# A change to a kernel

A Trainium2 kernel in raw Bass. Each change is traced through the code before it is run; then its result is given, and at the end why.

## The inputs

From the reference program:

~~~python
kernel_name = 'mk_flamingo_gated_d2_seqx_r4_65f1d5'
~~~

The reference program's inputs, by name, type and shape:

~~~text
x: float32 [16, 256, 256]
ctx_2048: float32 [16, 256, 512]
mask_BxS2_if0: int32 [16, 256]
g_xattn: float32 [2]
g_ffn: float32 [2]
L0_xattn_Wq: float32 [256, 1024]
L0_xattn_Wkv: float32 [512, 2048]
L0_xattn_null_kv: float32 [2, 64]
L0_xattn_Wout: float32 [1024, 256]
L0_xattn_ln_scale: float32 [256]
L0_xattn_ln_bias: float32 [256]
L0_ffn_w1: float32 [1024, 256]
L0_ffn_b1: float32 [1024]
L0_ffn_w2: float32 [256, 1024]
L0_ffn_b2: float32 [256]
L1_xattn_W_in: float32 [256, 256]
L1_xattn_b_in: float32 [256]
L1_xattn_g_res: float32 [256]
L1_xattn_g_init: float32 [512]
L1_ffn_router_scale: float32 [256]
L1_ffn_router_w: float32 [256, 8]
L1_ffn_gating_w: float32 [8, 2, 512, 256]
L1_ffn_linear_w: float32 [8, 512, 256]
L1_ffn_per_expert_scale: float32 [8]
~~~

## The kernel

This version passes the check below. Parts that the changes do not touch are left out, as marked.

~~~python
import numpy as np
import concourse.bass as bass
from concourse import mybir
from contextlib import ExitStack
FP32 = mybir.dt.float32
FP16 = mybir.dt.float16
FP8 = mybir.dt.float8e4
I32 = mybir.dt.int32
U32 = mybir.dt.uint32
ALU = mybir.AluOpType
ACT = mybir.ActivationFunctionType
AX = mybir.AxisListType
P = 128
NB, NTOK, D = 16, 256, 256
CTX = 512
HEADS, DH = 16, 64
INNER = HEADS * DH
HID0 = 4 * D
E, HID, TOPK = 8, 512, 2
TT = NTOK // P
CHUNKS = 12
KD, KC, KF, KH0 = D // P, CTX // P, INNER // P, HID0 // P
PAIRS = HEADS // 2
NTOKENS = NB * NTOK
WS = 64.0
# ... lines 26 to 29 left out
EXPERT_ROWS = NTOKENS
N_TILES = NTOKENS * TOPK // P + E
TABLE_COLS = ((E - 1) * EXPERT_ROWS + N_TILES * P + P - 1) // P
# ... lines 33 to 39 stand in the diff
         ("k", True, PRE), ("w2", False, POST),
         ("k", True, PRE), ("v", True, PRE),
         ("xhT", True, POST), ("v", True, PRE), ("win", False, POST),
# ... lines 43 to 48 stand in the diff
        self.half, self.par = half, par
    @property
    def n(self):
        return self.half * 2 + self.par
    def shift(self, k):
        return Batch(self.half + (self.par + k) // 2, (self.par + k) % 2)
class WorkBanks:
# ... lines 56 to 58 left out
        self.full = [list(c) for c in self.count]
# ... lines 60 to 62 left out
    def units(self, parts, base):
        at, local, pos = {}, [[0] * NWORK, [0] * NWORK], 0
        for name, halved, part in UNITS:
# ... lines 66 to 84 left out
        self.full = self.count
# ... lines 86 to 98 left out
def at_least(eng, sem, value):
    if not (isinstance(value, int) and value <= 0):
        eng.wait_ge(sem, value)
def pick(view, n):
    if isinstance(n, int):
        return view[n]
    one = view[bass.ds(n, 1)]
    return one.rearrange("o p a b -> (o p) a b") if len(one.shape) == 4 else one.rearrange("o p a -> (o p) a")
def pick1(i):
# ... lines 108 to 114 stand in the diff
    with es:
        phase = [es]
        def sb(name, shape, dt=FP32):
            return phase[-1].enter_context(nc.sbuf_tensor(name, shape, dt))
        def sem(name):
            return es.enter_context(nc.semaphore(name))
# ... lines 121 to 132 left out
        before = sb("before", [P, P], FP16)
# ... lines 134 to 154 left out
        Wqh, Wql = sb("Wqh", [P, KD, INNER], FP16), sb("Wql", [P, KD, INNER], FP16)
        Wkh, Wkl = sb("Wkh", [P, KC, 2 * INNER], FP16), sb("Wkl", [P, KC, 2 * INNER], FP16)
        Woh, Wol = sb("Woh", [P, KF, D], FP16), sb("Wol", [P, KF, D], FP16)
        W1h, W1l = sb("W1h", [P, KD, HID0], FP16), sb("W1l", [P, KD, HID0], FP16)
# ... lines 159 to 165 stand in the diff
        sc_b = sb("sc_b", [P, D])
        bi_b = sb("bi_b", [P, D])
        bin_b = sb("bin_b", [P, D])
        gi_b = sb("gi_b", [P, D])
        bidx = sb("bidx", [P, 2, NB])
        cx = [sb(f"cx{i}", [P, TT, CTX]) for i in range(2)]
        xl = [sb(f"xl{i}", [P, TT, D]) for i in range(2)]
        o16 = sb("o16", [P, TT, D], FP16)
        tokid = sb("tokid", [P, TT], I32)
        phase.append(ExitStack())
        tri = sb("tri", [P, P])
        ones32 = sb("ones32", [P, P])
        nk_b = sb("nk_b", [P, DH])
        nvc = sb("nvc", [P, 1])
# ... lines 180 to 182 left out
        graw = sb("graw", [P, 4])
        lensi = sb("lensi", [NB, NTOK], I32)
# ... lines 185 to 191 stand in the diff
        w2s = sb("w2s", [P, KD, HID0])
        wis = sb("wis", [P, KD, D])
        prodn = sb("prodn", [P, HEADS, DH])
        wn = sb("wn", [P, KD, HEADS])
        stg = [sb(f"stg{n}", [P, 2 * CTX]) for n in range(CHUNKS)]
        phase.pop().close()
        qh = [sb(f"qh{i}", [P, KF, NTOK], FP16) for i in range(2)]
        ql = [sb(f"ql{i}", [P, KF, NTOK], FP16) for i in range(2)]
        kh = [sb(f"kh{i}", [P, KF, NTOK], FP16) for i in range(2)]
        kl = [sb(f"kl{i}", [P, KF, NTOK], FP16) for i in range(2)]
        vh = [sb(f"vh{i}", [P, TT, INNER], FP16) for i in range(2)]
        vl = [sb(f"vl{i}", [P, TT, INNER], FP16) for i in range(2)]
        xres = sb("xres", [P, TT, D])
        xn = sb("xn", [P, TT, D])
# ... lines 206 to 212 stand in the diff
        prob = sb("prob", [P, 2, TT, NTOK])
        mx = sb("mx", [P, 2, TT])
        nm = sb("nm", [P, 2, TT])
        rs = sb("rs", [P, 2, TT])
        d0 = sb("d0", [P, 2, TT])
# ... lines 218 to 225 stand in the diff
        x1 = sb("x1", [P, TT, D])
        x1Th, x1Tl = sb("x1Th", [P, KD, NTOK], FP16), sb("x1Tl", [P, KD, NTOK], FP16)
        hq = sb("hq", [P, KH0, NTOK], FP8)
        x2 = sb("x2", [P, TT, D])
        xh = sb("xh", [P, TT, D])
        xhTh, xhTl = sb("xhTh", [P, KD, NTOK], FP16), sb("xhTl", [P, KD, NTOK], FP16)
        onehot = sb("onehot", [P, 2, NTOK], FP16)
        bnd = sb("bnd", [P, NTOK])
        bcur = sb("bcur", [P, 2, 1])
        bcur2 = sb("bcur2", [P, 2])
# ... lines 236 to 244 stand in the diff
        ve = {n: sb("ve_" + n, [P, TT]) for n in ("ln1", "lno", "ln2", "ln3", "ln4", "ctx")}
        rt = {n: [sb(f"rt_{n}{i}", [P, TT]) for i in range(3)] for n in ("ln3", "ln4")}
# ... lines 247 to 285 left out
        S = [pb("S0"), pb("S1")]
        T = [pb("T0"), pb("T1")]
        O = pb("O")
        W = [pb(f"W{i}") for i in range(NWORK)]
        G0, G1, AP_, XP, Y = S[0], S[1], T[0], T[1], O
        setup_banks = [S[0], S[1], T[0], T[1], O, W[0], W[1], W[2]]
        banks_of = {n + 1: setup_banks[n % 8] for n in range(12)}
        s_w = [sem(f"weights_in{n}") for n in range(CHUNKS)]
# ... lines 294 to 296 left out
        s_made, s_madev = sem("pool_setup"), sem("vector_setup")
        s_pre, s_const = sem("patterns"), sem("constants")
        s_tanh, s_udveg, s_nvsel = sem("gates_tanh"), sem("g_res_scaled"), sem("null_value_rows")
        s_high, s_low = sem("chunk_high"), sem("chunk_low_by_pool")
        s_upe, s_uact, s_udve = sem("setup_tensor"), sem("setup_scalar"), sem("setup_vector")
        s_init = sem("setup_done")
# ... lines 303 to 307 left out
        full = [sem(f"work_full{k}") for k in range(NWORK)]
        half = [sem(f"work_high{k}") for k in range(NWORK)]
        free = [sem(f"work_free{k}") for k in range(NWORK)]
# ... lines 311 to 322 left out
        s_rden = sem("reciprocals")
        s_prob = [sem("prob_normed0"), sem("prob_normed1")]
        s_pT = [sem("probT0"), sem("probT1")]
        s_pTh = [sem("probT_high0"), sem("probT_high1")]
        s_pTl = [sem("probT_low0"), sem("probT_low1")]
# ... lines 328 to 341 stand in the diff
        s_rec = sem("records_ready")
        s_scat = [sem(f"records_out{i}") for i in range(TT * TOPK)]
        s_x3o, s_x4o = sem("x3_out"), sem("x4_out")
# ... lines 345 to 396 left out
        def wait_apart(eng, sem, value):
            if isinstance(value, int):
                at_least(eng, sem, value)
            else:
                value = eng.compute_val(value)
                eng.wait_ge(s_init, 1)
                eng.wait_ge(sem, value)
# ... lines 404 to 413 left out
        def _(sp):
            for n, (src, _, _) in enumerate(chunks):
                dst = stg[n][:, :] if len(src.shape) == 2 else stg[n][:, :].rearrange("p (a b) -> p a b", b=D)
                sp.dma_start(dst, src).then_inc(s_w[n], 16)
# ... lines 418 to 423 left out
            for dst, src in later:
                sp.dma_start(dst, src, allow_slow_non_contiguous=True).then_inc(s_later, 16)
            sp.dma_start(cx[0][:, :, :], ctx_v[0]).then_inc(s_c[0], 16)
# ... lines 427 to 431 left out
            sp.dma_start(x4_d[NTOKENS:ALL_ROWS, :], zrow[:, :]).then_inc(s_x4o, 16)
            sp.wait_ge(s_init, 1)
            work = WorkBanks()
# ... lines 435 to 442 left out
            def rows_out(i, post, work):
                k, nfull, _ = work.at["win"][0]
                wait_apart(sp, free[k], nfull)
                sp.dma_start(pick(acc_v, post.n), x3[:, :, :]).then_inc(s_x3o, 16)
                wait_apart(sp, s_nrm["ln4"], post.n + 1)
                sp.dma_start(pick(x4_v, post.n), x4[:, :, :]).then_inc(s_x4o, 16)
            def step(i, parts):
                work.begin(i.n, parts)
                post, nxt = i.shift(-1), i.shift(2)
                if ATTN in parts and PRE in parts:
                    wait_apart(sp, s_nrm["ln1"], i.n + 1)
                    wait_apart(sp, s_u, i.n + 1)
                if PRE in parts and not (isinstance(i.n, int) and i.n + 2 >= NB):
                    sp.dma_start(xl[nxt.par][:, :, :], pick(x_v, nxt.n)).then_inc(s_x[nxt.par], 16)
                    sp.dma_start(cx[nxt.par][:, :, :], pick(ctx_v, nxt.n)).then_inc(s_c[nxt.par], 16)
# ... lines 458 to 473 left out
                if ATTN in parts:
                    for k, nfull, _ in work.at["gT"]:
                        wait_apart(sp, free[k], nfull)
# ... lines 477 to 484 left out
            sp.wait_ge(s_x4o, 16 * (NB + 1))
# ... lines 486 to 498 left out
        def _(pool):
            made = [0]
            def link(ins):
                made[0] += 1
                ins.then_inc(s_made, 1)
                pool.wait_ge(s_made, made[0])
# ... lines 505 to 522 left out
            link(pool.iota(table_at[:, :], pattern=[[EXPERT_ROWS, E]], base=0, channel_multiplier=0,
                           allow_small_or_imprecise_dtypes=True))
            link(pool.iota(tcol[:, :], pattern=[[1, N_TILES]], base=0, channel_multiplier=0,
# ... lines 526 to 531 stand in the diff
                link(pool.tensor_scalar(stg[n][:, :], stg[n][:, :], WS, None, ALU.mult))
                pool.tensor_tensor(chunks[n][2], stg[n][:, :], chunks[n][1], ALU.subtract).then_inc(s_low, 1)
            pool.wait_ge(s_init, 1)
            own = StepCount(POOL_STEPS)
            work = WorkBanks()
            def step(i, parts):
                own.begin(i.n)
                nxt, post = i.shift(1), i.shift(-1)
                def link(ins):
                    n = own.add()
                    ins.then_inc(s_pool, 1)
                    wait_apart(pool, s_pool, n)
# ... lines 544 to 553 left out
                if PRE in parts:
                    rstd_of("ln1", nxt, 1e-5).then_inc(s_rstd["ln1"], 1)
                if POST in parts:
# ... lines 557 to 562 left out
                    rstd_of("lno", post, 1e-6 * WS * WS).then_inc(s_rstd["lno"], 1)
                if PRE in parts:
                    wait_apart(pool, s_css, nxt.n + 1)
                    link(pool.tensor_scalar(ve["ctx"][:, :], css[:, :], 1.0 / CTX, 1e-5, ALU.mult, ALU.add))
                    pool.tensor_tensor(rc[:, :], ve["ctx"][:, :], neghalf[:, :], ALU.pow).then_inc(s_rstd["ctx"], 1)
                if POST in parts:
# ... lines 569 to 578 left out
                    pool.tensor_scalar(dec[:, :, :], arg[:, :, :], 0.0, None, ALU.min).then_inc(s_argm, 1)
                    link(rstd_of("ln3", post, 1e-5))
                    link(rms_of_normed("ln3", 1e-5))
                    pool.tensor_tensor(s3[:, :], rr["ln3"][:, :], rstd["ln3"][:, :], ALU.mult).then_inc(s_rstd["ln3"], 1)
# ... lines 583 to 591 stand in the diff
                    link(pool.tensor_scalar(lst[:, :, :], lst[:, :, :], WS, None, ALU.mult))
                    link(pool.tensor_copy(lsp[:, 0, :, :], lst[:, :, :]))
                    pool.tensor_tensor(lsp[:, 1, :, :], lst[:, :, :], lsp[:, 0, :, :], ALU.subtract).then_inc(s_lsp, 1)
                if POST in parts:
# ... lines 596 to 602 left out
            wait_apart(pool, s_x4o, 16 * (NB + 1))
# ... lines 604 to 624 left out
        def _(act):
            A = nc.scalar.activation
            for dst, src in small:
                act.dma_start(dst, src, allow_slow_non_contiguous=True).then_inc(s_small, 16)
            def high(n):
                act.wait_ge(s_w[n], 16)
                A(chunks[n][1], stg[n][:, :], ACT.Copy, scale=WS).then_inc(s_high, 1)
            def natural_out(dst, unit, scale=1.0, **form):
                act.wait_ge(s_upe, unit)
                A(dst, banks_of[unit][:, :], ACT.Copy, scale=scale, **form).then_inc(s_uact, 1)
# ... lines 635 to 648 left out
            for n in range(3, len(chunks)):
                high(n)
                if n == len(chunks) - 3:
                    act.wait_ge(s_later, 16 * len(later))
                    A(tg[:, :], graw[:, :], ACT.Tanh).then_inc(s_tanh, 1)
            act.wait_ge(s_init, 1)
            work = WorkBanks()
            def step(i, parts):
                work.begin(i.n, parts)
                nxt, post = i.shift(1), i.shift(-1)
                def one(name, m, dst, scale=1.0):
                    k, nfull, _ = work.at[name][m]
                    act.wait_ge(full[k], nfull)
                    A(dst, W[k][:, :], ACT.Copy, scale=scale).then_inc(half[k], 1)
                def attn_high(m):
                    act.wait_ge(s_pv, i.n * 8 + 2 * m + 2)
                    A(aTh[:, 2 * m:2 * m + 2, :].rearrange("p a b -> p (a b)"), O[:, :], ACT.Copy).then_inc(s_oh, 1)
                def flat(ap):
                    return ap.rearrange("p a b -> p (a b)")
                def prob_high(j):
                    for h in range(2):
                        act.wait_ge(s_pT[h], i.n * 8 + j + 1)
                        at_least(act, s_pv, i.n * 8 + j)
                        A(flat(pTh[:, h, :, :]), T[h][:, :], ACT.Copy).then_inc(s_pTh[h], 1)
                def exps(j):
# ... lines 674 to 681 left out
                    A(p0[:, :, :], d0[:, :, :], ACT.Exp).then_inc(s_p0, 1)
                def norm(j):
                    act.wait_ge(s_rden, i.n * 8 + j + 1)
                    for t in range(TT):
                        ins = A(prob[:, 1, t, :], prob[:, 1, t, :], ACT.Copy, scale=rden[:, 1, t:t + 1])
                    ins.then_inc(s_prob[1], 1)
                def whole(name, dst):
# ... lines 689 to 694 stand in the diff
                    one("k", m, flat(kh[nxt.par][:, 2 * m:2 * m + 2, :]), 1 / WS)
                def v_high(m):
                    one("v", m, vh[nxt.par][:, m // 2, (m % 2) * 512:(m % 2 + 1) * 512], 1 / WS)
                pre, post_, attn = PRE in parts, POST in parts, ATTN in parts
                for j in range(PAIRS):
                    if attn and j:
                        prob_high(j - 1)
                    if j == 1 and pre:
                        one("xT", 0, flat(xTh[:, :, :]))
# ... lines 704 to 710 stand in the diff
                            norm(j)
                    if j == 0:
                        if pre:
                            act.wait_ge(s_c[nxt.par], 16 * (nxt.half + 1))
                            one("ctxT", 0, flat(cTh[:, 0:2, :]))
                            one("ctxT", 1, flat(cTh[:, 2:4, :]))
# ... lines 717 to 731 left out
                    if j == 2:
                        if pre:
                            k_high(1)
                        if attn:
                            norm(j)
                            if post_:
                                k, nfull, _ = work.at["wout"][0]
                                act.wait_ge(full[k], nfull)
# ... lines 740 to 745 left out
                    if j == 3 and post_:
                        for m in range(4):
                            k, nfull, _ = work.at["w1"][m]
                            wait_apart(act, full[k], nfull)
# ... lines 750 to 752 left out
                            ins.then_inc(free[k], 1)
# ... lines 754 to 759 left out
                    if j == 5:
                        if post_:
                            act.wait_ge(s_argm, post.n + 1)
                            A(dec[:, :, :], dec[:, :, :], ACT.Exp, scale=DT).then_inc(s_dec, 1)
# ... lines 764 to 776 left out
                    if j == 7:
# ... lines 778 to 791 left out
                        if post_:
                            act.wait_ge(s_dl, post.n + 1)
                            A(wk[:, :, 1:2], dl[:, :, :], ACT.Exp).then_inc(s_e1, 1)
# ... lines 795 to 798 left out
            def table_in(i, r):
                at = act.value_load(row0[0:1, pick1(i)], min_val=0, max_val=TABLE_ROWS - P)
                act.dma_start(trow[r][:, :], table_d[bass.ds(at, P), :]).then_inc(s_tab[r], 16)
            def x_high(i, r):
                act.wait_ge(s_xp, i + 1)
                A(xgh[r % 2][:, :, :].rearrange("p a b -> p (a b)"), XP[:, 0:D], ACT.Copy).then_inc(s_xgh, 1)
            def tile(i, quarter, r, front, back):
# ... lines 806 to 813 left out
                if back:
                    act.wait_ge(s_ap, i)
                    at_least(act, s_lin, i - 1)
                    A(aH[:, :], AP_[:, :], ACT.Copy).then_inc(s_ah, 1)
                if front:
                    act.wait_ge(s_g0, i + 1)
                    at_least(act, s_act, i)
                    A(gel[:, :], G0[:, :], ACT.Gelu_apprx_tanh, scale=1 / WS).then_inc(s_gel, 1)
# ... lines 822 to 825 left out
        def _(pe):
            M = nc.tensor.matmul
            def mm3(o, lh, ll, rh, rl, start, stop):
                M(o, lh, rh, start=start, stop=False)
                M(o, lh, rl, start=False, stop=False)
                return M(o, ll, rh, start=False, stop=stop)
            def tr(o, src, n=P):
                return nc.tensor.transpose(o, src, ident[0:n, 0:n])
# ... lines 834 to 855 left out
            M(banks_of[8][:, NB:2 * NB], tri[:, :], lensT[:, 1, :], start=False, stop=True).then_inc(s_upe, 1)
# ... lines 857 to 861 left out
            for k in range(KD):
                for c in range(2):
                    ins = tr(banks_of[11][:, k * D + c * P:k * D + (c + 1) * P], wis[:, c, k * P:(k + 1) * P])
            ins.then_inc(s_upe, 1)
            pe.wait_ge(s_udve, 5)
            pe.wait_ge(s_nvsel, 1)
# ... lines 868 to 874 stand in the diff
            work = WorkBanks()
            def step(i, parts):
                work.begin(i.n, parts)
                nxt, post = i.shift(1), i.shift(-1)
                N_, B_ = nxt.par, i.par
                def bank(name, m=0):
                    k, nfull, _ = work.at[name][m]
                    at_least(pe, free[k], nfull - 1)
                    return W[k], full[k]
                def evicted(name, m=0):
                    k, nfull, _ = work.at[name][m]
                    pe.wait_ge(free[k], nfull)
                def scores(j):
                    for h in range(2):
                        at_least(pe, s_exp[h], i.n * 8 + j)
                    for t in range(TT):
                        tok = slice(t * P, (t + 1) * P)
# ... lines 892 to 908 left out
                def values(j):
# ... lines 910 to 914 left out
                    for kt in range(2):
                        for n in range(3):
                            for h in range(2):
                                f = slice((2 * j + h) * DH, (2 * j + h + 1) * DH)
                                lhs = (vl if n == 2 else vh)[B_][:, kt, f]
                                rhs = (pTl if n == 1 else pTh)[:, h, kt, :]
                                ins = M(O[h * DH:(h + 1) * DH, c], lhs, rhs, start=(kt == 0 and n == 0),
                                        stop=(kt == 1 and n == 2))
                    ins.then_inc(s_pv, 1)
# ... lines 924 to 930 stand in the diff
                    o, s = bank("ctxT", m)
                    for k in range(2):
                        for t in range(TT):
                            ins = tr(o[:, k * NTOK + t * P:k * NTOK + (t + 1) * P],
                                     cx[N_][:, t, (2 * m + k) * P:(2 * m + k + 1) * P])
# ... lines 936 to 957 left out
                def v_unit(m):
                    o, s = bank("v", m)
                    tok = slice((m // 2) * P, (m // 2 + 1) * P)
# ... lines 961 to 965 left out
                def s0_unit():
                    o, s = bank("s0")
                    for t in range(TT):
                        tok = slice(t * P, (t + 1) * P)
# ... lines 970 to 973 left out
                def wout_unit():
# ... lines 975 to 977 left out
                    for t in range(TT):
                        tok, c = slice(t * P, (t + 1) * P), slice(t * D, (t + 1) * D)
# ... lines 980 to 983 left out
                def w2_unit():
                    bank_of, nfull, _ = work.at["w2"][0]
                    last = dict((k, n) for k, n, _ in work.at["w1"])
                    last[bank_of] = nfull - 1
                    for k in last:
                        wait_apart(pe, free[k], last[k])
                    o, s = W[bank_of], full[bank_of]
                    for t in range(TT):
                        for k in range(KH0):
                            ins = M(o[:, t * D:(t + 1) * D], hq[:, k, t * P:(t + 1) * P], W2q[:, k, :],
                                    start=(k == 0), stop=(k == KH0 - 1))
                    ins.then_inc(s, 1)
                def count_unit():
                    pe.wait_ge(s_hot, post.n + 1)
                    o, s = bank("count")
                    M(o[:, 0:NTOK], ones16[:, :], onehot[:, 0, :], start=True, stop=False)
# ... lines 1000 to 1014 stand in the diff
                    for m in range(KD):
                        o, s = bank("gT", m)
                        for c in range(4):
                            ins = tr(o[:, c * P:(c + 1) * P], gst[:, c, m * P:(m + 1) * P])
                        ins.then_inc(s, 1)
                def logits_unit():
                    evicted("x4T")
# ... lines 1022 to 1027 left out
                def rank_unit():
# ... lines 1029 to 1034 left out
                    M(o[:, 2 * E:3 * E], ones16[:, :], msel[:, 1, :], start=False, stop=True).then_inc(s, 1)
                pre, post_, attn = PRE in parts, POST in parts, ATTN in parts
# ... lines 1037 to 1172 left out
        def _(dve):
            V = nc.vector
            made = [0]
            def link(ins):
                made[0] += 1
                ins.then_inc(s_madev, 1)
                dve.wait_ge(s_madev, made[0])
            dve.wait_ge(s_small, 16 * len(small))
            V.tensor_copy(lensf[:, :], lensi[:, :]).then_inc(s_udve, 1)
            dve.wait_ge(s_pre, 1)
            link(V.tensor_scalar(rowno[:, :], rowno[:, :], P - 1, None, ALU.bitwise_and))
# ... lines 1184 to 1193 stand in the diff
                V.scalar_tensor_tensor(chunks[n][2], stg[n][:, :], WS, chunks[n][1], ALU.mult, ALU.subtract)
            def null_key(k):
                dve.wait_ge(s_w[k], 16)
                link(V.tensor_tensor(prodn[:, :, :], stg[k][:, :].rearrange("p (h d) -> p h d", d=DH),
                                     nk_b[:, :].unsqueeze(1).broadcast_to([P, HEADS, DH]), ALU.mult))
                link(V.tensor_reduce(wn[:, k, :], prodn[:, :, :], AX.X, ALU.add))
                link(V.tensor_scalar(Wnh[:, k, :], wn[:, k, :], WS, None, ALU.mult))
                link(V.scalar_tensor_tensor(Wnl[:, k, :], wn[:, k, :], WS, Wnh[:, k, :], ALU.mult, ALU.subtract))
            null_key(0)
            low(0)
            for m in range(4):
                dve.wait_ge(s_uact, m + 1)
                c = slice((m % 2) * 512, (m % 2 + 1) * 512)
                V.scalar_tensor_tensor(W1l[:, m // 2, c], banks_of[2 + m][:, :], WS, W1h[:, m // 2, c],
                                       ALU.mult, ALU.subtract).then_inc(s_udve, 1)
# ... lines 1209 to 1234 left out
            for n in (len(chunks) - 2, len(chunks) - 1):
                low(n)
# ... lines 1237 to 1243 stand in the diff
                own.begin(i.n)
                work.begin(i.n, parts)
                nxt, post = i.shift(1), i.shift(-1)
# ... lines 1247 to 1249 left out
                def link(ins):
                    dve.wait_ge(s_step, done(ins))
                def low(name, m, dst, hi, scale=1.0):
                    k, _, nhalf = work.at[name][m]
                    dve.wait_ge(half[k], nhalf)
                    V.scalar_tensor_tensor(dst, W[k][:, :], scale, hi, ALU.mult, ALU.subtract).then_inc(free[k], 1)
# ... lines 1256 to 1272 left out
                def attn_low(m):
                    dve.wait_ge(s_oh, i.n * 4 + m + 1)
                    V.scalar_tensor_tensor(flat(aTl[:, 2 * m:2 * m + 2, :]), O[:, :], 1.0,
                                           flat(aTh[:, 2 * m:2 * m + 2, :]), ALU.mult, ALU.subtract).then_inc(s_ol, 1)
# ... lines 1277 to 1284 left out
                def null_arg(j):
                    dve.wait_ge(s_max, i.n * 8 + j + 1)
                    V.tensor_tensor(d0[:, :, :], nm[:, :, :], null(j), ALU.subtract).then_inc(s_d0, 1)
                def prob_low(j):
                    for h in range(2):
                        dve.wait_ge(s_pTh[h], i.n * 8 + j + 1)
                        V.scalar_tensor_tensor(flat(pTl[:, h, :, :]), T[h][:, :], 1.0, flat(pTh[:, h, :, :]),
                                               ALU.mult, ALU.subtract).then_inc(s_pTl[h], 1)
                def divide(j):
                    dve.wait_ge(s_p0, i.n * 8 + j + 1)
                    for h in range(2):
# ... lines 1296 to 1303 stand in the diff
                def attn_out():
                    k, nfull, _ = work.at["wout"][0]
                    dve.wait_ge(full[k], nfull)
                    src = [W[k][:, t * D:(t + 1) * D] for t in range(TT)]
                    stats("lno", src)
                def attn_out_scaled():
                    k, nfull, _ = work.at["wout"][0]
# ... lines 1311 to 1314 left out
                    ins.then_inc(free[k], 1)
                def add_residual():
                    k, nfull, _ = work.at["wout"][0]
                    dve.wait_ge(free[k], nfull)
# ... lines 1319 to 1325 left out
                def ffn_out():
                    k, nfull, _ = work.at["w2"][0]
                    dve.wait_ge(full[k], nfull)
                    for t in range(TT):
                        ins = V.tensor_tensor(o16[:, t, :], W[k][:, t * D:(t + 1) * D], bq_b[:, :], ALU.add)
                    ins.then_inc(free[k], 1)
                def ffn_residual():
                    k, nfull, _ = work.at["w2"][0]
                    dve.wait_ge(free[k], nfull)
# ... lines 1335 to 1337 left out
                def boundaries():
                    k, nfull, _ = work.at["count"][0]
                    dve.wait_ge(full[k], nfull)
                    V.tensor_scalar(bnd[:, :], W[k][:, 0:NTOK], 1.0, None, ALU.min).then_inc(free[k], 1)
                    dve.wait_ge(free[k], nfull)
                    V.tensor_tensor_scan(cum[:, :], bnd[:, :], zrow[:, :], 0.0, ALU.add, ALU.add).then_inc(s_cum, 1)
                def second_attn_out():
                    k, nfull, _ = work.at["win"][0]
                    dve.wait_ge(full[k], nfull)
                    dve.wait_ge(s_x2b, post.n + 1)
                    dve.wait_ge(s_x3o, 16 * (post.n + 1))
                    V.scalar_tensor_tensor(flat(x3[:, :, :]), W[k][:, :], tgs[:, 2:3], flat(xb[:, :, :]),
                                           ALU.mult, ALU.add).then_inc(free[k], 1)
                    dve.wait_ge(free[k], nfull)
                    stats("ln4", tiles(x3))
                def select():
                    dve.wait_ge(s_rms, post.n + 1)
                    k, nfull, _ = work.at["logits"][0]
                    dve.wait_ge(full[k], nfull)
                    for t in range(TT):
                        ins = V.tensor_scalar(lg[:, t, :], W[k][:, t * E:(t + 1) * E], rr["ln4"][:, t:t + 1], None, ALU.mult)
                    ins.then_inc(free[k], 1)
                    wait_apart(dve, free[k], nfull)
# ... lines 1361 to 1363 left out
                    V.tensor_tensor(dl[:, :, :], mx8[:, :, 1:2], mx8[:, :, 0:1], ALU.subtract).then_inc(s_dl, 1)
# ... lines 1365 to 1372 left out
                def take_ranks():
                    k, nfull, _ = work.at["rank"][0]
                    dve.wait_ge(full[k], nfull)
                    link(V.tensor_tensor(rk[:, :, :], W[k][:, 0:2 * E].rearrange("p (t e) -> p t e", t=TT),
                                         table_at[:, :].unsqueeze(1).broadcast_to([P, TT, E]), ALU.add))
                    V.tensor_tensor(table_at[:, :], W[k][:, 2 * E:3 * E], table_at[:, :], ALU.add).then_inc(free[k], 1)
# ... lines 1379 to 1402 left out
                pre, post_, attn = PRE in parts, POST in parts, ATTN in parts
                for j in range(PAIRS):
# ... lines 1405 to 1409 left out
                    if j == 0 and pre:
                        dve.wait_ge(s_x[nxt.par], 16 * (nxt.half + 1))
                        stats("ln1", tiles(xl[nxt.par]))
                    if j == 1:
                        if post_:
                            attn_out_scaled()
# ... lines 1416 to 1421 stand in the diff
                    if j == 6 and post_:
                        low("xhT", 0, flat(xhTl[:, :, :]), flat(xhTh[:, :, :]))
                    if j == 7 and post_:
# ... lines 1425 to 1430 stand in the diff
                            low("ctxT", 1, flat(cTl[:, 2:4, :]), flat(cTh[:, 2:4, :]))
                            normed("ln1", nxt, xn, tiles(xl[nxt.par]), rstd["ln1"]).then_inc(s_nrm["ln1"], 1)
                        if post_:
# ... lines 1434 to 1442 left out
                    if j == 2:
# ... lines 1444 to 1449 left out
                        if pre:
                            q_low(2)
                            q_low(3)
                            k, nfull, _ = work.at["s0"][0]
                            dve.wait_ge(full[k], nfull)
                            V.tensor_scalar(flat(ns0[nxt.par][:, :, :]), W[k][:, 0:TT * HEADS], -SM / WS, None, ALU.mult)\
                                .then_inc(free[k], 1)
# ... lines 1457 to 1468 left out
                    if j == 5:
                        if pre:
                            k_low(3)
                        if post_:
                            dve.wait_ge(s_dec, post.n + 1)
                            V.scalar_tensor_tensor(flat(dec[:, :, :]), flat(arg[:, :, :]), 0.0, flat(dec[:, :, :]),
                                                   ALU.is_le, ALU.mult).then_inc(s_gt, 1)
                        if pre:
                            v_low(0)
                        if post_:
                            normed("ln3", post, xh, tiles(x2), s3).then_inc(s_nrm["ln3"], 1)
                    if j == 6:
                        if pre:
                            v_low(1)
                        if attn:
# ... lines 1484 to 1495 stand in the diff
                            v_low(2)
                            v_low(3)
                        if attn:
                            prob_low(j)
                        if post_:
# ... lines 1501 to 1513 left out
            def link(ins):
                made_b[0] += 1
                ins.then_inc(s_tiles, 1)
                dve.wait_ge(s_tiles, made_b[0])
# ... lines 1518 to 1543 left out
            def tile(i, quarter, r, front, back):
                if isinstance(i, int) and i == 0:
                    x_low(0, 0)
                if back:
                    dve.wait_ge(s_ah, i)
                    V.scalar_tensor_tensor(aL[:, :], AP_[:, :], 1.0, aH[:, :], ALU.mult, ALU.subtract).then_inc(s_al, 1)
                if front:
                    dve.wait_ge(s_g1, i + 1)
                    dve.wait_ge(s_gel, i + 1)
                    V.scalar_tensor_tensor(hid[:, :], G1[:, :], 1 / WS, gel[:, :], ALU.mult, ALU.mult).then_inc(s_act, 1)
# ... lines 1554 to 1578 left out
    for i, (shape, dtype) in enumerate(_OUTS):
# ... lines 1580 to 1585 left out
~~~

## The check

Each version is built for the chip and then run in the instruction-level simulator with its race detector on. The run must end, and the outputs must be finite and agree with the reference within bounds. A version can fail by a data race, a semaphore race, a deadlock, NaN or inf, wrong values, a read of memory that it has not written, or a refusal by the build. The simulator fills memory that was never written with NaN and refuses most reads of bytes that still belong to an earlier tile.

## Change 1, to the kernel above

~~~diff
--- before.py
+++ after.py
@@ -33,7 +33,7 @@
 TABLE_ROWS = TABLE_COLS * P
 ALL_ROWS = NTOKENS + P
 PRE, ATTN, POST = "pre", "attn", "post"
-UNITS = [("p0T", False, POST), ("ctxT", True, PRE), ("ctxT", True, PRE), ("wout", False, POST),
+UNITS = [("p0T", True, POST), ("ctxT", True, PRE), ("ctxT", True, PRE), ("wout", False, POST),
          ("xT", True, PRE), ("k", True, PRE), ("q", True, PRE), ("q", True, PRE),
          ("k", True, PRE), ("x1T", True, POST), ("q", True, PRE), ("q", True, PRE), ("s0", False, PRE),
          ("w1", False, POST), ("w1", False, POST), ("w1", False, POST), ("w1", False, POST), ("count", False, POST),
@@ -43,6 +43,7 @@
          ("v", True, PRE), ("v", True, PRE), ("x4T", False, POST), ("logits", False, POST),
          ("gT", True, ATTN), ("gT", True, ATTN), ("rank", False, POST)]
 NWORK = 3
+NULL_ROWS = 96
 LOOP_START, LOOP_STEPS = 2, NB - 4
 class Batch:
     def __init__(self, half, par):
@@ -108,7 +109,7 @@
     return slice(i, i + 1) if isinstance(i, int) else bass.ds(i, 1)
 VECTOR_STEPS = 40
 POOL_CHUNKS = (4, 6)
-POOL_STEPS = 18
+POOL_STEPS = 20
 def build(nc, x, ctx, lens, g_xattn, g_ffn, Wq, Wkv, null_kv, Wout, ln_scale, ln_bias, w1, b1, w2, b2,
           W_in, b_in, g_res, g_init, router_scale, router_w, gating_w, linear_w, expert_scale, out):
     es = ExitStack()
@@ -159,7 +160,7 @@
         W2q = sb("W2q", [P, KH0, D], FP8)
         Wih, Wil = sb("Wih", [P, KD, D], FP16), sb("Wil", [P, KD, D], FP16)
         Wnh, Wnl = sb("Wnh", [P, KD, HEADS], FP16), sb("Wnl", [P, KD, HEADS], FP16)
-        Wnv = sb("Wnv", [HEADS, D])
+        Wnv = sb("Wnv", [NULL_ROWS, D], FP16)
         rw = sb("rw", [P, KD, E])
         b1c = sb("b1c", [P, KH0])
         bq_b = sb("bq_b", [P, D])
@@ -185,7 +186,7 @@
         lensf = sb("lensf", [NB, NTOK])
         lensT = sb("lensT", [P, 2, NB])
         neg = sb("neg", [P, 2, NB])
-        nvsel = sb("nvsel", [P, KF, HEADS])
+        nvsel = sb("nvsel", [P, KF, NULL_ROWS])
         fillt = sb("fillt", [P, TABLE_COLS, 2], I32)
         rowno = sb("rowno", [P, TABLE_COLS], I32)
         w1s = sb("w1s", [P, KH0, D])
@@ -206,7 +207,8 @@
         xTh, xTl = sb("xTh", [P, KD, NTOK], FP16), sb("xTl", [P, KD, NTOK], FP16)
         cTh, cTl = sb("cTh", [P, KC, NTOK], FP16), sb("cTl", [P, KC, NTOK], FP16)
         ns0 = [sb(f"ns0{i}", [P, TT, HEADS]) for i in range(2)]
-        u = [sb(f"u{i}", [P, TT, D]) for i in range(2)]
+        u = sb("u", [P, TT, D])
+        uh, ul = [sb(f"uh{i}", [P, TT, D], FP16) for i in range(2)], [sb(f"ul{i}", [P, TT, D], FP16) for i in range(2)]
         sq = sb("sq", [P, TT, CTX], FP16)
         css = sb("css", [P, TT])
         rc = sb("rc", [P, TT])
@@ -218,8 +220,8 @@
         p0 = sb("p0", [P, 2, TT])
         den = sb("den", [P, 2, TT])
         rden = sb("rden", [P, 2, TT])
-        p0n = [sb(f"p0n{i}", [P, TT, HEADS]) for i in range(2)]
-        p0T = sb("p0T", [HEADS, NTOK])
+        p0n = [sb(f"p0n{i}", [P, TT, NULL_ROWS]) for i in range(2)]
+        p0T = sb("p0T", [NULL_ROWS, NTOK], FP16)
         pTh, pTl = sb("pTh", [P, 2, 2, NTOK], FP16), sb("pTl", [P, 2, 2, NTOK], FP16)
         aTh, aTl = sb("aTh", [P, KF, NTOK], FP16), sb("aTl", [P, KF, NTOK], FP16)
         xb = sb("xb", [P, TT, D])
@@ -236,9 +238,10 @@
         cum = sb("cum", [P, NTOK])
         arg = sb("arg", [P, 2, NTOK])
         dec = sb("dec", [P, 2, NTOK])
+        dech, decl = sb("dech", [P, 2, NTOK], FP16), sb("decl", [P, 2, NTOK], FP16)
         x3 = sb("x3", [P, TT, D])
-        x4 = sb("x4", [P, TT, D])
-        x4T = sb("x4T", [P, KD, NTOK])
+        x4 = xh
+        x4T = xn
         st = {n: sb("st_" + n, [P, TT, 6]) for n in ("ln1", "lno", "ln2", "ln3", "ln4")}
         mv = {n: sb("mv_" + n, [P, TT, 2]) for n in st}
         rstd = {n: sb("rstd_" + n, [P, TT]) for n in st}
@@ -328,14 +331,14 @@
         s_pv = sem("attn_out")
         s_oh = sem("attn_high")
         s_ol = sem("attn_low")
-        s_u = sem("u_ready")
+        s_u, s_us = sem("u_ready"), sem("u_split")
         s_xb = sem("xres_biased")
         s_x2b = sem("x2_biased")
         s_hot = sem("boundary_onehot")
         s_cum = sem("boundary_cum")
         s_argm = sem("decay_arg")
         s_dec = sem("decay_exp")
-        s_gt = sem("decay_ready")
+        s_gt, s_gts = sem("decay_ready"), sem("decay_split")
         s_ms = sem("experts_selected")
         s_dl = sem("logit_gap")
         s_e1 = sem("second_exp")
@@ -526,6 +529,8 @@
                            allow_small_or_imprecise_dtypes=True))
             link(pool.iota(tokid[:, :], pattern=[[P, TT]], base=0, channel_multiplier=1))
             link(pool.iota(rowno[:, :], pattern=[[1, TABLE_COLS]], base=0, channel_multiplier=TABLE_COLS))
+            for n in range(2):
+                link(pool.memset(p0n[n][:, :, :], 0.0))
             pool.memset(fillt[:, :, :], 0).then_inc(s_pre, 1)
             for n in POOL_CHUNKS:
                 pool.wait_ge(s_high, n + 1)
@@ -583,9 +588,17 @@
                     for t in range(TT):
                         ins = pool.tensor_tensor(xb[:, t, :], x2[:, t, :], bin_b[:, :], ALU.add)
                     ins.then_inc(s_x2b, 1)
+                    wait_apart(pool, s_gt, post.n + 1)
+                    link(pool.tensor_copy(dech[:, :, :], dec[:, :, :]))
+                    pool.tensor_tensor(decl[:, :, :], dec[:, :, :], dech[:, :, :], ALU.subtract).then_inc(s_gts, 1)
                     rstd_of("ln4", post, 1e-5).then_inc(s_rstd["ln4"], 1)
                     wait_apart(pool, s_rstd["ln4"], post.n + 1)
                     rms_of_normed("ln4", 1e-6).then_inc(s_rms, 1)
+                if PRE in parts:
+                    wait_apart(pool, s_u, nxt.n + 1)
+                    link(pool.tensor_copy(uh[nxt.par][:, :, :], u[:, :, :]))
+                    pool.tensor_tensor(ul[nxt.par][:, :, :], u[:, :, :], uh[nxt.par][:, :, :], ALU.subtract)\
+                        .then_inc(s_us, 1)
                 if ATTN in parts:
                     wait_apart(pool, s_lw, 16 * (i.n + 1))
                     wait_apart(pool, s_lo, 16 * i.n)
@@ -689,6 +702,10 @@
                     k, nfull, _ = work.at[name][0]
                     act.wait_ge(full[k], nfull)
                     A(dst, W[k][0:dst.shape[0], 0:dst.shape[1]], ACT.Copy).then_inc(free[k], 1)
+                def one_of(name, dst):
+                    k, nfull, _ = work.at[name][0]
+                    act.wait_ge(full[k], nfull)
+                    A(dst, W[k][0:dst.shape[0], 0:dst.shape[1]], ACT.Copy).then_inc(half[k], 1)
                 def q_high(m):
                     one("q", m, flat(qh[nxt.par][:, 2 * m:2 * m + 2, :]), 1 / WS)
                 def k_high(m):
@@ -704,7 +721,7 @@
                     if j == 6 and post_:
                         one("xhT", 0, flat(xhTh[:, :, :]))
                     if j == 0 and post_:
-                        whole("p0T", p0T[:, :])
+                        one_of("p0T", p0T[:, :])
                     if attn:
                         exps(j)
                         if j == 3:
@@ -868,7 +885,7 @@
             for n in (CHUNKS - 2, CHUNKS - 1):
                 pe.wait_ge(s_w[n], 16)
             for f in range(KF):
-                ins = M(banks_of[12][0:HEADS, 0:D], nvsel[:, f, :], stg[CHUNKS - 2 + f // 4][:, (f % 4) * D:(f % 4 + 1) * D],
+                ins = M(banks_of[12][0:NULL_ROWS, 0:D], nvsel[:, f, :], stg[CHUNKS - 2 + f // 4][:, (f % 4) * D:(f % 4 + 1) * D],
                         start=(f == 0), stop=(f == KF - 1))
             ins.then_inc(s_upe, 1)
             pe.wait_ge(s_init, 1)
@@ -924,7 +941,7 @@
                 def p0T_unit():
                     o, s = bank("p0T")
                     for t in range(TT):
-                        ins = tr(o[0:HEADS, t * P:(t + 1) * P], p0n[post.par][:, t, :])
+                        ins = tr(o[0:NULL_ROWS, t * P:(t + 1) * P], p0n[post.par][:, t, :])
                     ins.then_inc(s, 1)
                 def ctxT_unit(m):
                     pe.wait_ge(s_c[N_], 16 * (nxt.half + 1))
@@ -1000,15 +1017,16 @@
                     M(o[:, 0:NTOK], ones16[:, :], onehot[:, 1, :], start=False, stop=True).then_inc(s, 1)
                 def win_unit():
                     evicted("xhT")
-                    pe.wait_ge(s_gt, post.n + 1)
-                    pe.wait_ge(s_u, post.n + 1)
+                    pe.wait_ge(s_gts, post.n + 1)
+                    pe.wait_ge(s_us, post.n + 1)
                     o, s = bank("win")
                     for t in range(TT):
                         tok, c = slice(t * P, (t + 1) * P), slice(t * D, (t + 1) * D)
                         for k in range(KD):
                             mm3(o[:, c], xhTh[:, k, tok], xhTl[:, k, tok], Wih[:, k, :], Wil[:, k, :], k == 0, False)
                         for k in range(2):
-                            ins = M(o[:, c], dec[:, k, tok], u[post.par][:, k, :], start=False, stop=(k == 1))
+                            ins = mm3(o[:, c], dech[:, k, tok], decl[:, k, tok], uh[post.par][:, k, :],
+                                      ul[post.par][:, k, :], False, k == 1)
                     ins.then_inc(s, 1)
                 def gating_units():
                     pe.wait_ge(s_gw, 16 * (i.n + 1))
@@ -1184,10 +1202,13 @@
             V.tensor_scalar(fillt[:, :, 0], rowno[:, :], NTOKENS, None, ALU.add).then_inc(s_const, 1)
             dve.wait_ge(s_upe, 1)
             V.tensor_copy(lensT[:, :, :].rearrange("p a b -> p (a b)"), banks_of[1][:, 0:2 * NB]).then_inc(s_udve, 1)
-            V.tensor_copy(nvsel[0:64, :, :].rearrange("p a b -> p (a b)")[:, 0:127:18],
-                          nvc[0:64, :].broadcast_to([64, KF]))
-            V.tensor_copy(nvsel[64:128, :, :].rearrange("p a b -> p (a b)")[:, 1:128:18],
-                          nvc[64:128, :].broadcast_to([64, KF])).then_inc(s_nvsel, 1)
+            every, last = NULL_ROWS + 2, (NULL_ROWS + 2) * (KF - 1) + 1
+            for part in range(2):
+                r = slice(64 * part, 64 * part + 64)
+                for at in range(part, NULL_ROWS, 32):
+                    ins = V.tensor_copy(nvsel[r, :, :].rearrange("p a b -> p (a b)")[:, at:at + last:every],
+                                        nvc[r, :].broadcast_to([64, KF]))
+            ins.then_inc(s_nvsel, 1)
             V.tensor_scalar(gres64[:, :], gresc[:, :], WS, None, ALU.mult).then_inc(s_udveg, 1)
             def low(n):
                 dve.wait_ge(s_high, n + 1)
@@ -1237,7 +1258,9 @@
             dve.wait_ge(s_upe, 12)
             dve.wait_ge(s_low, len(POOL_CHUNKS))
             dve.wait_ge(s_fill, 16)
-            V.tensor_scalar(Wnv[:, :], banks_of[12][0:HEADS, 0:D], WS, None, ALU.mult).then_inc(s_init, 1)
+            link(V.tensor_scalar(Wnv[:, :], banks_of[12][0:NULL_ROWS, 0:D], WS, None, ALU.mult))
+            V.scalar_tensor_tensor(Wnv[64:64 + HEADS, :], banks_of[12][64:64 + HEADS, 0:D], WS, Wnv[64:64 + HEADS, :],
+                                   ALU.mult, ALU.subtract).then_inc(s_init, 1)
             own = StepCount(VECTOR_STEPS)
             work = WorkBanks()
             def step(i, parts):
@@ -1296,8 +1319,10 @@
                         dve.wait_ge(s_exp[h], i.n * 8 + j + 1)
                     link(V.tensor_tensor(den[:, :, :], rs[:, :, :], p0[:, :, :], ALU.add))
                     link(V.reciprocal(rden[:, :, :], den[:, :, :]))
-                    V.tensor_tensor(p0n[i.par][:, :, 2 * j:2 * j + 2].rearrange("p t h -> p h t"), p0[:, :, :],
-                                    rden[:, :, :], ALU.mult).then_inc(s_rden, 1)
+                    V.tensor_tensor(p0n[i.par][:, :, :].rearrange("p t (r s) -> p r s t", s=32)[:, :, 2 * j:2 * j + 2, :],
+                                    p0[:, :, :].unsqueeze(1).broadcast_to([P, NULL_ROWS // 32, 2, TT]),
+                                    rden[:, :, :].unsqueeze(1).broadcast_to([P, NULL_ROWS // 32, 2, TT]),
+                                    ALU.mult).then_inc(s_rden, 1)
                     for t in range(TT):
                         ins = V.tensor_scalar(prob[:, 0, t, :], prob[:, 0, t, :], rden[:, 0, t:t + 1], None, ALU.mult)
                     ins.then_inc(s_prob[0], 1)
@@ -1416,6 +1441,7 @@
                         if pre:
                             low("xT", 0, flat(xTl[:, :, :]), flat(xTh[:, :, :]))
                     if j == 2 and post_:
+                        dve.wait_ge(s_x4o, 16 * (post.n + 1))
                         normed("ln2", post, xh, tiles(x1), rstd["ln2"]).then_inc(s_nrm["ln2"], 1)
                     if j == 5 and post_:
                         ffn_residual()
@@ -1425,6 +1451,11 @@
                         second_attn_out()
                     if attn:
                         divide(j)
+                    if j == 0 and post_:
+                        k, _, nhalf = work.at["p0T"][0]
+                        dve.wait_ge(half[k], nhalf)
+                        V.scalar_tensor_tensor(p0T[32:32 + HEADS, :], W[k][32:32 + HEADS, 0:NTOK], 1.0,
+                                               p0T[32:32 + HEADS, :], ALU.mult, ALU.subtract).then_inc(free[k], 1)
                     if j == 0:
                         if pre:
                             low("ctxT", 0, flat(cTl[:, 0:2, :]), flat(cTh[:, 0:2, :]))
@@ -1484,12 +1515,12 @@
                             attn_low(2)
                     if j == 7:
                         if post_:
-                            dve.wait_ge(s_x4o, 16 * (post.n + 1))
                             normed("ln4", post, x4, tiles(x3), rstd["ln4"]).then_inc(s_nrm["ln4"], 1)
                         if pre:
                             dve.wait_ge(s_rstd["ctx"], nxt.n + 1)
+                            at_least(dve, s_us, nxt.n)
                             for t in range(TT):
-                                ins = V.scalar_tensor_tensor(u[nxt.par][:, t, :], cx[nxt.par][:, t, 0:D], rc[:, t:t + 1],
+                                ins = V.scalar_tensor_tensor(u[:, t, :], cx[nxt.par][:, t, 0:D], rc[:, t:t + 1],
                                                              gi_b[:, :], ALU.mult, ALU.mult)
                             ins.then_inc(s_u, 1)
                         if pre:
~~~

### Trace

**Step 1. Hunks in order.**
- `UNITS`: `p0T` becomes halved, so its bank uses `half` and then `free`.
- `NULL_ROWS = 96`; `POOL_STEPS` goes from 18 to 20.
- `Wnv` becomes [96, 256] FP16; `nvsel` becomes [P, 8, 96] (setup phase).
- `u` becomes one buffer; `uh`, `ul` pairs are added.
- `p0n` becomes [P, 2, 96]; `p0T` becomes [96, 256] FP16.
- `dech`, `decl` are added; `x4 = xh`, `x4T = xn`.
- Semaphores `s_us`, `s_gts` are added.
- Pool setup: two memsets of `p0n`. Pool step: splits of `dec` and `u`.
- ACT: `one_of` replaces `whole` for `p0T`.
- PE: null-value matmul to 96 rows, `p0T` transposes to 96 rows, `win` in split FP16.
- DVE: `nvsel` copies, `Wnv` split, `divide` writes three copies, `p0T` low rows, the `s_x4o` wait moves to j == 2, `u` waits on `s_us`.

**Step 2. Do the `nvsel` indices land right?** Head 2f+part in copy r sits at flat 96f + 2f + part + 32r, that is 98f + at. `every` = 98 and `last` = 98·7+1 = 687. For at = 65 the slice is 65:752:98, eight elements, the last at 751, below 768. Partitions 0–63 carry part 0 and 64–127 carry part 1. The copies are in order on the Vector queue and the last one increments `s_nvsel`. The Trainium skill says this queue is strict FIFO. The zero fill of `nvsel` is in left-out lines. The indices agree.

**Step 3. Does the 96-row product give the right sum?** ACT writes all of `p0T` as FP16. DVE, after `half`, replaces rows 32–47 by the remainder. Rows 0–15 and 64–79 stay high. `Wnv` is high at 0–15 and 32–47, and DVE replaces 64–79 by the remainder after `link`. The contraction gives hi·hi + lo·hi + hi·lo. The starts 32 and 64 are quadrant starts. Rows between need finite values, and that is what the zeroed `p0n` provides. The sum is sound provided that fill holds.

**Step 4. `divide` operand shapes.** Output view p r s t with counts 3, 2, 2 and steps 32, 1, 96 elements; inputs are broadcast to the same shape. For j = 7 the columns are 14–15, 46–47, 78–79, inside 96. This is a partition dim and three free dims, all in SBUF.

**Step 5. Pool counts and a possible cycle.** One added `link` for `dech` and one for `uh` take 18 to 20. Pool waits on `s_gt`, which DVE gives at j == 5, then gives `s_gts`; PE's `win` needs that; DVE at j == 7 reads `win`, then `stats("ln4")` feeds Pool's `rstd_of("ln4")`, which stands after the `dec` split. `s_u` comes from DVE after `normed("ln4")`, and Pool waits on it after `rstd` of ln4. No wait points backwards.

**Step 6. Single `u` and pair `uh`.** DVE writes `u` for nxt.n after `at_least(dve, s_us, nxt.n)`: 0 for the first batch, 1 for the second, 15 for the last. `uh[nxt.par]` shares its parity with post, read by `win`; Pool writes it only after `s_u`, which DVE issues after `second_attn_out` waited for `full` of `win`. The reuse is ordered.

**Step 7. `x4 = xh`.** At j == 2 DVE waits for `s_x4o` at 16·(post.n+1). The `zrow` DMA gives 16 and each earlier batch 16, so for post.n = 0 it is 16, for 7 it is 128, for 15 it is 256: all earlier x4 output DMAs have landed. The ln3 contents of `xh` go to `xhT`, whose eviction precedes `win`, which precedes ln4. `x4T = xn` has equal shape (2×256); its PE reads end at `logits`, which `select` awaits; where `select` and the x4T copy are issued is in left-out lines.

**Step 8. Where does `p0n` lie when Pool clears it in setup?** The added lines are:

`for n in range(2): link(pool.memset(p0n[n][:, :, :], 0.0))`

They stand before `pool.memset(fillt...)` and before `pool.wait_ge(s_init, 1)`. But `p0n` is allocated after `phase.pop().close()`, so its bytes are those the setup buffers gave back. `tokid` and `o16`, in contrast, are allocated before `phase.append(ExitStack())`.

Setup bytes per partition, in order: `tri` 512, `ones32` 512, `nk_b` 256, `nvc` 4, `graw` 16, `lensi` and `lensf` 2048, `lensT` and `neg` 256, `nvsel` 3072, `fillt` 2368, `rowno` 1184, `w1s` 8192, `w2s` 8192, `wis` 2048, `prodn` 4096, `wn` 128. That is 32884, plus whatever lines 180–182 hold. `stg` then takes 12 × 4096 = 49152, so the region ends at 82036 or later.

Second phase up to `p0n`: `qh`, `ql`, `kh`, `kl` 32768, `vh`, `vl` 16384, `xres`, `xn` 4096, `xTh`, `xTl` 2048, `cTh`, `cTl` 4096, `ns0` 256, `u` 2048, `uh`, `ul` 4096, `sq` 2048, `css`, `rc` 16, `prob` 4096, seven small buffers 112. The sum is 72064. `p0n` is 2 × 768 bytes, at 72064–73600.

`stg[9]` starts at 32884 + 36864 = 69748 and ends at 73844. So `p0n` lies inside `stg[9]`, or a neighbouring chunk if the unseen lines or padding shift it by some KiB. Either way it is within a staging buffer.

**Step 9. Does anything order that memset against the chunk?** SP issues `sp.dma_start(dst, src).then_inc(s_w[n], 16)` for all twelve chunks at once, with no wait shown. ACT reads `stg[n]` in `high(n)` after `s_w[n]`; DVE reads it in `low`, or Pool for chunks 4 and 6, and PE too for 10 and 11. The memset is preceded in the printed code only by `link`s on `s_made` and by iotas. No wait on `s_w[9]`, `s_high` or the consumers stands before it, and Pool's first waits on `s_high` come after. Lines 505–522 are left out, but the printed `s_made` chain is Pool's own. An ordering after the last read of the chunk would be needed, while `pool.memset(fillt...)` behind it signals `s_pre`, on which DVE waits with `dve.wait_ge(s_pre, 1)` before its `low` work, so such an order would close a cycle.

Both outcomes are bad: a clear after the DMA destroys weight data, and a clear before it leaves weights in the padding columns. The unordered pair of writes is itself the fault.

**Step 10. Weighing.** The arithmetic, semaphores and aliases of the steps check out on the printed lines. The setup memset of a second-phase buffer collides with a staging DMA, on every schedule unordered. The race detector should meet it in setup, ahead of any comparison of values. The forecast is a data race between Pool's clear of `p0n` and the load of, or a read from, a `stg` chunk.

Verdict before the run: it fails with a data race (chance of passing: 8 in 100).

### Result

The version failed with a data race.

~~~text
RaceCondition: Single-core race (core 0)
WRITE(stg9) without proper synchronization with prior op WRITE(p0n0) which is Pool instruction #22, but this WRITE is only synchronized with Pool instructions through #4. The current op is SDMA packets on HWDGE queue of SP (qSPDynamicHW) engines 0,1,2,3,4,5,6,7,8,9,10,11,12,13,14,15 (#12 on engine 0).
Prior Instruction I-446 :  PL Memset wait:S[pool_setup]>=16 out=[dt.float32@p0n0_set:[[192, 128], [1, 192]]] mode=Const constant=0  update:S[pool_setup]++1
Current Instruction I-64 :  SP DMACopy out=[dt.float32@stg9_set:[[1024, 128], [1, 1024]]] in=[dt.float32@in_L0_xattn_Wkv_dram_set+787456:[[2048, 128], [1, 1024]]] queue=qSPDynamicHW mode=Copy oob_is_err=True cce_op=AluOpType.bypass single_packet=False ant_dge_precooked=True  update:S[weights_in9]+=16
~~~

## Trying a fix

Steps 8 and 9 found this: Pool instruction #22 clears `p0n0` in setup, and SP's load of `stg9` writes the same bytes, ordered only after Pool #4. The clears belong on the Vector queue, after its setup waits and before `s_init`, since `divide` writes there too.

~~~diff
--- before.py
+++ after.py
@@ -530,6 +530,4 @@
             link(pool.iota(tokid[:, :], pattern=[[P, TT]], base=0, channel_multiplier=1))
             link(pool.iota(rowno[:, :], pattern=[[1, TABLE_COLS]], base=0, channel_multiplier=TABLE_COLS))
-            for n in range(2):
-                link(pool.memset(p0n[n][:, :, :], 0.0))
             pool.memset(fillt[:, :, :], 0).then_inc(s_pre, 1)
             for n in POOL_CHUNKS:
@@ -1260,4 +1258,6 @@
             dve.wait_ge(s_fill, 16)
             link(V.tensor_scalar(Wnv[:, :], banks_of[12][0:NULL_ROWS, 0:D], WS, None, ALU.mult))
+            for n in range(2):
+                link(V.memset(p0n[n][:, :, :], 0.0))
             V.scalar_tensor_tensor(Wnv[64:64 + HEADS, :], banks_of[12][64:64 + HEADS, 0:D], WS, Wnv[64:64 + HEADS, :],
                                    ALU.mult, ALU.subtract).then_inc(s_init, 1)
~~~

After `s_upe` 12, `s_low`, `low(11)`, which waits for `s_high` 12, and the `link` on `Wnv`, every staging load and read is over, so the clears touch free bytes. `link` orders them before `divide`, and `s_init` publishes them. The `s_madev` and `s_made` counts adapt themselves. What remains is a fault the first one hid, in the aliases `x4` and `x4T`, the `p0T` order around `divide(0)`, or the Pool count of 20, each resting partly on left-out lines. Chance of passing: 80 in 100.

The patched version passed the check.

The run confirms that with the clears behind Vector's setup waits the race is gone and the outputs agree with the reference; the patched version was not run on a chip. The patch cures the fault: each clear now follows the staging reads and precedes `divide`. That every read of `stg9` is over by then rests partly on left-out lines: Vector's own `low` for that chunk must stand in lines 1209 to 1234, ahead of the `link` on `Wnv` that the clears follow. The patch keeps the whole change and moves only the two clears. The check did not bear out the faults that the forecast feared.

## Why change 1 failed

The deciding rule comes from the code: buffers allocated after `phase.pop().close()` can share bytes with the setup buffers, and where one does, a setup-time write to it whose value is to be kept must come after the last use of the setup buffer beneath it.

Before the change, no printed setup line wrote `p0n`. `divide` was its printed writer, and it runs in the steps, behind `s_init`, which Vector raises only after its waits for `s_upe`, `s_low` and the chunks' `s_high`.

A chip is exposed too: the Trainium skill's page on DMA gives the completion semaphore as the ordering available, and none links the load to the clear on Pool. A clear landing between the load and the read in `high` would zero part of the chunk (not run).

The trace in hindsight. Steps 8 and 9 decided it, and the sums 32884, 72064 and 69748 to 73844 recount correctly.

Step 9's "Both outcomes are bad" is not shown. A clear before the load leaves finite weights in the padding columns, but those meet `Wnv` rows built from unselected `nvsel` columns. Those rows are zero if the left-out fill of `nvsel` is zero, so that branch likely costs nothing. A clear after the load and before the chunk's last read is the harmful one.

Step 2 rested on that unseen fill, step 3 on the clear of `p0n`, and step 7 left the place of `select` open. The patched version keeps the aliases, splits and waits of steps 2 to 7 and passes, so the check raises none of those doubts.

To carry over. When a change adds a setup-time initialisation of a buffer, check whether that buffer is allocated after the setup phase closes; if so, add up whether a setup buffer lies beneath it, and find what orders the new write after the last write and read of that buffer.
